# A change to a kernel

A Trainium2 kernel in raw Bass. Each change is traced through the code before it is run; then its result is given, and at the end why.

## The inputs

From the reference program:

~~~python
kernel_name = 'mk_prb_d2_jaxref_r8_9d579f'
~~~

The reference program's inputs, by name, type and shape:

~~~text
L0_attn_x: float32 [16, 512, 128]
L0_attn_ln1_g: float32 [128]
L0_attn_ln1_b: float32 [128]
L0_attn_Wq: float32 [128, 1024]
L0_attn_bq: float32 [1024]
L0_attn_Wk: float32 [128, 1024]
L0_attn_bk: float32 [1024]
L0_attn_Wv: float32 [128, 1024]
L0_attn_bv: float32 [1024]
L0_attn_Wg: float32 [128, 1024]
L0_attn_bg: float32 [1024]
L0_attn_decay_logit: float32 [16]
L0_attn_Wo: float32 [1024, 128]
L0_attn_bo: float32 [128]
L0_attn_ln2_g: float32 [128]
L0_attn_ln2_b: float32 [128]
L0_attn_W1: float32 [128, 512]
L0_attn_b1: float32 [512]
L0_attn_W2: float32 [512, 128]
L0_attn_b2: float32 [128]
L0_ffn_w1_w: float32 [512, 128]
L0_ffn_w1_s: float32 [512]
L0_ffn_w2_w: float32 [512, 128]
L0_ffn_w2_s: float32 [512]
L0_ffn_h1_w: float32 [512, 512]
L0_ffn_h1_s: float32 [512]
L0_ffn_h2_w: float32 [512, 512]
L0_ffn_h2_s: float32 [512]
L0_ffn_w3_w: float32 [128, 512]
L0_ffn_w3_s: float32 [128]
L1_attn_Wq: float32 [128, 128]
L1_attn_Wk: float32 [128, 128]
L1_attn_Wv: float32 [128, 256]
L1_attn_Wg: float32 [128, 256]
L1_attn_gk_w1: float32 [128, 16]
L1_attn_gk_w2: float32 [16, 128]
L1_attn_gk_b2: float32 [128]
L1_attn_g_norm_w: float32 [64]
L1_attn_Wo: float32 [256, 128]
L1_ffn_Wq: float32 [128, 128]
L1_ffn_bq: float32 [128]
L1_ffn_Wk: float32 [128, 128]
L1_ffn_bk: float32 [128]
L1_ffn_Wv: float32 [128, 128]
L1_ffn_bv: float32 [128]
L1_ffn_Wo: float32 [128, 128]
L1_ffn_bo: float32 [128]
L1_ffn_router_w: float32 [128, 1]
L1_ffn_router_b: float32 [1]
L1_ffn_W1: float32 [4, 128, 512]
L1_ffn_b1: float32 [4, 512]
L1_ffn_W2: float32 [4, 512, 128]
L1_ffn_b2: float32 [4, 128]
L1_ffn_ln1_g: float32 [128]
L1_ffn_ln1_b: float32 [128]
L1_ffn_ln2_g: float32 [128]
L1_ffn_ln2_b: float32 [128]
~~~

## The kernel

This version passes the check below. Parts that the changes do not touch are left out, as marked.

~~~python
from contextlib import ExitStack
import concourse.bass as bass
from concourse import mybir
P = 128
BATCH, SEQ = 16, 512
TILES = SEQ // P
EPS = 1e-5
BANK = 512
F32 = mybir.dt.float32
F32R = mybir.dt.float32r
I32 = mybir.dt.int32
ALU = mybir.AluOpType
ACT = mybir.ActivationFunctionType
AX = mybir.AxisListType
HEADS0, DH0 = 16, 64
FB0 = HEADS0 * DH0 // P
HID = 512 // P
A_QKVG, A_W1 = 0, 4 * FB0
A_S1 = A_W1 + HID
A_S2 = A_S1 + HID
A_H1 = A_S2 + HID
A_H2 = A_H1 + HID * HID
A_SPLIT = A_H2 + HID * HID
A_WO, A_W2, A_W3 = 0, FB0, FB0 + HID
A_PLAIN = A_W3 + HID
A_COLS = ["ln1_g", "ln1_b", "ln2_g", "ln2_b", "bvkgq", "b1", "s1", "s2", "h1s", "h2s", "decay"]
A_COLN = [1, 1, 1, 1, 4 * FB0, HID, HID, HID, HID, HID, FB0]
A_AT = {n: sum(A_COLN[:i]) for i, n in enumerate(A_COLS)}
A_NCOL = sum(A_COLN)
OUT_SCALE0 = 0.5 * DH0 ** -0.5
def prepare_weights(nc, name, raw_dram, split_hi, split_lo, chunks, bias_products=None, psum_bias=None, by_dim=(), base=0):
    widest = max(n for _, n, _ in chunks)
    with ExitStack() as ctx:
        raw = [ctx.enter_context(nc.sbuf_tensor(f"{name}_raw{i}", [P, widest * P], F32)) for i in range(2)]
        loaded = [ctx.enter_context(nc.semaphore(f"{name}_loaded{i}")) for i in range(2)]
        multiplied = ctx.enter_context(nc.semaphore(f"{name}_multiplied"))
        scaled = ctx.enter_context(nc.semaphore(f"{name}_scaled"))
        hi_done = ctx.enter_context(nc.semaphore(f"{name}_hi_done"))
        lo_done = ctx.enter_context(nc.semaphore(f"{name}_lo_done"))
        block = ctx.enter_context(nc.Block())
        @block.sync
        def _(sp):
            for i, (first, n, _) in enumerate(chunks):
                if i >= 2:
                    sp.wait_ge(lo_done, i - 1)
                sp.dma_start(raw[i % 2][:, 0:n * P], raw_dram[:, first * P:(first + n) * P]).then_inc(loaded[i % 2], 16)
        @block.tensor
        def _(pe):
            for i, (first, n, _) in enumerate(chunks):
                pe.wait_ge(loaded[i % 2], 16 * (i // 2 + 1))
                for blk, col, vec in bias_products or []:
                    if first <= blk < first + n:
                        w = raw[i % 2][:, (blk - first) * P:(blk - first + 1) * P]
                        nc.tensor.matmul(psum_bias[:, col:col + 1], w, vec, start=True, stop=True)
                pe.drain().then_inc(multiplied, 1)
        @block.scalar
        def _(act):
            for i, (first, n, scale) in enumerate(chunks):
                w = raw[i % 2][:, 0:n * P]
                act.wait_ge(loaded[i % 2], 16 * (i // 2 + 1))
                act.wait_ge(multiplied, i + 1)
                if scale is not None:
                    nc.scalar.activation(w, w, ACT.Copy, scale=scale).then_inc(scaled, 1)
                else:
                    act.drain().then_inc(scaled, 1)
        @block.vector
        def _(dve):
            for i, (first, n, _) in enumerate(chunks):
# ... lines 69 to 76 left out
                dve.wait_ge(scaled, i + 1)
                nc.vector.tensor_copy(hi, w).then_inc(hi_done, 1)
                dve.wait_ge(hi_done, i + 1)
                nc.vector.tensor_tensor(lo, w, hi.bitcast(F32), ALU.subtract).then_inc(lo_done, 1)
def counted(base, per, add):
    return max(add, 0) if isinstance(base, int) and base == 0 else base * per + add
def banks_in_turn(order, uses_of, ring):
    return {u: ring[n % len(ring)] for n, u in enumerate(u for step in order for u in uses_of(step))}
L_OF = {"P": 1, "M": 0, "T": -1, "X": -2}
# ... lines 86 to 118 left out
def layer0_uses(step):
    _, kind, i = step
    if kind in ("v", "k", "g", "q", "h1", "w1"):
        return [f"{kind}{i}"]
    if kind == "gate":
        return [f"gate_a{i}", f"gate_b{i}"]
    return {"xT": ["xT"], "yT": ["yT"], "hT": ["hT"]}.get(kind, ["w2"] if kind == "w2" and i == 0 else [])
def layer0_sequences(nc, psum, w_hi, w_lo, w_plain, col, bias, half_bias, decay, rows, ident, s1_half, s12_half, minus_half, eps,
                     d_x, d_x1, d_g1):
    with ExitStack() as ctx:
        def sb(name, shape, dt=F32):
            return ctx.enter_context(nc.sbuf_tensor("a_" + name, shape, dt))
        S = {}
        def sems(*names):
            for n in names:
                S[n] = ctx.enter_context(nc.semaphore("a_" + n))
        def cut(t):
            return slice(t * P, (t + 1) * P)
        def blk(w, i):
            return w[:, i * P:(i + 1) * P]
        OUTS = 4
# ... lines 140 to 147 left out
        x1 = sb("x1", [P, TILES, P])
# ... lines 149 to 173 left out
        g1_hi = sb("g1_hi", [P, HID, SEQ], F32R)
        g1_lo = sb("g1_lo", [P, HID, SEQ], F32R)
        ga = sb("ga", [P, HID, SEQ])
        TOK, RING = 7, (0, 1, 2, 3, 4, 5, 6)
# ... lines 178 to 182 left out
        def bank(u):
            return psum[:, bank_of[u], :]
# ... lines 185 to 190 left out
        FREE = {"xT": ("xT_lo", 1, 1), "yT": ("yT_lo", 1, 1), "hT": ("hT_lo", 1, 1), "w2": ("x1", 1, 1)}
# ... lines 192 to 199 left out
        def live(r):
            return [step for step in order if 0 <= r + L_OF[step[0]] < BATCH]
# ... lines 202 to 204 left out
        def run(eng, rounds):
            for r in range(-1, 3):
                rounds(0, r, live(r))
            with eng.Fori(3, BATCH - 1) as b:
                rounds(b, 0, order)
            for r in range(BATCH - 1, BATCH + 2):
                rounds(0, r, live(r))
        @block.sync
        def _(sp):
            def rounds(base, add, now):
                def upto(stage, per, k):
                    return counted(base, per, (add + L_OF[stage]) * per + k)
                def seq(d, stage):
                    s = base + (add + L_OF[stage])
                    return d[s] if isinstance(s, int) else d[bass.ds(s, 1)].rearrange("a p t d -> (a p) t d")
                for stage, kind, i in now:
# ... lines 221 to 226 left out
                    elif kind == "g1_st":
                        sp.wait_ge(S["g1_lo"], upto(stage, HID, HID))
                        for part, src in enumerate((g1_hi, g1_lo)):
                            sp.dma_start(seq(d_g1[part], stage), src[:, :, :].bitcast(F32)).then_inc(S["g1_out"], 16)
                    elif kind == "x1":
                        sp.wait_ge(S["x1"], upto(stage, 1, 1))
                        sp.dma_start(seq(x1_rows, stage), x1[:, :, :]).then_inc(S["x1_out"], 16)
            run(sp, rounds)
            sp.wait_ge(S["x1_out"], 16 * BATCH)
# ... lines 236 to 240 left out
                def upto(stage, per, k, back=0):
                    return counted(base, per, (add - back + L_OF[stage]) * per + k)
                def take(u):
                    here = [x for step in now for x in layer0_uses(step)]
                    here = here[:here.index(u)]
                    for back in range(3):
                        if back:
                            if not looped and add - back < -1:
                                return
                            here = [x for step in (order if looped else live(add - back)) for x in layer0_uses(step)]
                        same = [x for x in here if bank_of[x] == bank_of[u]]
                        if same:
                            s, per, k = FREE[same[-1]]
                            pe.wait_ge(S[s], upto(stage_of[same[-1]], per, k, back))
                            return
                def product(out, w_blocks, x_hi, x_lo):
                    last = 3 * len(w_blocks) - 1
                    n = 0
                    for k, w in enumerate(w_blocks):
                        for a, c in ((blk(w_hi, w), x_hi[k]), (blk(w_lo, w), x_hi[k]), (blk(w_hi, w), x_lo[k])):
                            mm = nc.tensor.matmul(out, a, c, start=(n == 0), stop=(n == last))
                            n += 1
                    return mm
                def turned(u, src):
                    for t in range(TILES):
                        mm = nc.tensor.transpose(bank(u)[:, cut(t)], src[:, t, :], ident[:, :])
                    return mm
# ... lines 268 to 327 left out
        def _(act):
            def rounds(base, add, now):
                def upto(stage, per, k):
                    return counted(base, per, (add + L_OF[stage]) * per + k)
                def turn_on(u):
                    stage = stage_of[u]
                    act.wait_ge(S[stage + "_filled"], upto(stage, len(uses[stage]), uses[stage].index(u) + 1))
                def h0_high(stage, i):
                    act.wait_ge(S["h0"], upto(stage, HID, i + 1))
                    nc.scalar.copy(h0_hi[:, i, :], h0[:, i % 2, :]).then_inc(S["h0_hi"], 1)
                for stage, kind, i in now:
# ... lines 339 to 348 left out
                    elif kind == "h1":
                        turn_on(f"h1{i}")
                        act.wait_ge(S["g1_lo"], upto(stage, HID, i - 1))
                        if i == 0:
                            act.wait_ge(S["g1_out"], upto(stage, 32, 0))
                        nc.scalar.activation(g1[:, i % 2, :], bank(f"h1{i}"), ACT.Gelu, scale=col("h1s", i))
                        nc.scalar.activation(g1_hi[:, i, :], bank(f"h1{i}"), ACT.Gelu, scale=col("h1s", i)).then_inc(S["g1"], 1)
                    elif kind == "xT":
                        turn_on("xT")
# ... lines 358 to 380 left out
        def _(dve):
            def rounds(base, add, now):
                def upto(stage, per, k):
                    return counted(base, per, (add + L_OF[stage]) * per + k)
                def turn_on(u):
                    stage = stage_of[u]
                    dve.wait_ge(S[stage + "_filled"], upto(stage, len(uses[stage]), uses[stage].index(u) + 1))
                def low(src, hi, dst, s):
                    nc.vector.tensor_tensor(dst, src, hi.bitcast(F32), ALU.subtract).then_inc(s, 1)
                for stage, kind, i in now:
                    if kind == "k":
# ... lines 392 to 472 left out
                    elif kind == "x1":
# ... lines 474 to 476 left out
                        nc.vector.tensor_tensor(x1[:, :, :], bank("w2").rearrange("p (t d) -> p t d", t=TILES), acc[:, :, :],
                                                ALU.add).then_inc(S["x1"], 1)
            run(dve, rounds)
        @block.gpsimd
        def _(pool):
            def rounds(base, add, now):
                def upto(stage, per, k):
                    return counted(base, per, (add + L_OF[stage]) * per + k)
                def wide(row):
                    return rows[:, row:row + 1, :].to_broadcast([P, TILES, P])
                for stage, kind, i in now:
# ... lines 488 to 514 left out
                    elif kind == "hn":
                        pool.wait_ge(S["x1"], upto(stage, 1, 0))
                        pool.wait_ge(S["xb2"], upto(stage, 1, 1))
                        nc.gpsimd.tensor_tensor(acc[:, :, :], x2[:, :, :], xr[:, :, :], ALU.add).then_inc(S["acc"], 1)
            run(pool, rounds)
HANDED = {}
def layer0(nc, d_x, d_split, d_plain, d_cols, d_rows, d_ident, d_x1):
    d_g1 = nc.dram_tensor("g1_scratch", (2, BATCH, P, HID, SEQ), F32, kind="Internal").ap()
    HANDED.update(split=d_split, plain=d_plain, cols=d_cols, rows=d_rows, g1=d_g1)
    with ExitStack() as ctx:
        def sb(name, shape, dt=F32):
            return ctx.enter_context(nc.sbuf_tensor("a_" + name, shape, dt))
        def sem(name):
            return ctx.enter_context(nc.semaphore("a_" + name))
# ... lines 529 to 541 left out
        psum = ctx.enter_context(nc.psum_tensor("a_psum", [P, 8, BANK], F32))
        def col(name, i=0):
            return cols[:, A_AT[name] + i:A_AT[name] + i + 1]
        def cols_of(name):
            return cols[:, A_AT[name]:A_AT[name] + dict(zip(A_COLS, A_COLN))[name]]
        with ExitStack() as c1:
            consts_in = c1.enter_context(nc.semaphore("a_consts_in"))
            consts_done = c1.enter_context(nc.semaphore("a_consts_done"))
            tanh_done = c1.enter_context(nc.semaphore("a_tanh_done"))
            block = c1.enter_context(nc.Block())
            @block.sync
            def _(sp):
                sp.dma_start(cols[:, :], d_cols).then_inc(consts_in, 16)
                sp.dma_start(rows[:, :, :], d_rows).then_inc(consts_in, 16)
                sp.dma_start(ident[:, :], d_ident).then_inc(consts_in, 16)
                sp.dma_start(w_plain[:, :], d_plain[:, 0:A_W3 * P]).then_inc(consts_in, 16)
            @block.scalar
            def _(act):
                act.wait_ge(consts_in, 64)
                nc.scalar.activation(decay[:, :], cols_of("decay"), ACT.Tanh, scale=0.5).then_inc(tanh_done, 1)
            @block.vector
            def _(dve):
                nc.vector.memset(minus_half[:, :], -0.5).then_inc(consts_done, 1)
                nc.vector.memset(eps[:, :], EPS).then_inc(consts_done, 1)
                dve.wait_ge(consts_in, 64)
                nc.vector.tensor_scalar(s1_half[:, :], cols_of("s1"), 0.5, None, ALU.mult).then_inc(consts_done, 1)
                dve.wait_ge(consts_done, 3)
                nc.vector.tensor_tensor(s12_half[:, :], s1_half[:, :], cols_of("s2"), ALU.mult).then_inc(consts_done, 1)
                wo = w_plain[:, A_WO * P:(A_WO + FB0) * P]
                nc.vector.tensor_scalar(wo, wo, OUT_SCALE0, None, ALU.mult).then_inc(consts_done, 1)
                dve.wait_ge(tanh_done, 1)
                nc.vector.tensor_scalar(decay[:, :], decay[:, :], 0.5, 0.5, ALU.mult, ALU.add).then_inc(consts_done, 1)
# ... lines 574 to 579 left out
        with ExitStack() as c2:
            bias_done = c2.enter_context(nc.semaphore("a_bias_done"))
            block = c2.enter_context(nc.Block())
            @block.vector
            def _(dve):
                nc.vector.tensor_tensor(bias[:, 0:4 * FB0], psum[:, 0, 0:4 * FB0], cols_of("bvkgq"), ALU.add).then_inc(bias_done, 1)
                nc.vector.tensor_tensor(bias[:, 4 * FB0:], psum[:, 0, 4 * FB0:4 * FB0 + HID], cols_of("b1"), ALU.add).then_inc(bias_done, 1)
                dve.wait_ge(bias_done, 2)
                nc.vector.tensor_scalar(half_bias[:, :], bias[:, 0:4 * FB0], 0.5, None, ALU.mult).then_inc(bias_done, 1)
        layer0_sequences(nc, psum, w_hi, w_lo, w_plain, col, bias, half_bias, decay, rows, ident, s1_half, s12_half, minus_half, eps,
                         d_x, d_x1, d_g1)
GH, GDK, GDV = 4, 32, 64
HEADS1, DH1 = 16, 8
ROWG, HPG = 4, 4
EXPERTS = 4
B_GQ, B_GK, B_VG = 0, 1, 2
B_MQ = B_VG + 2 * GH * GDV // P
B_MK, B_MV = B_MQ + 1, B_MQ + 2
B_W1 = B_MV + 1
B_GZ = B_W1
B_SPLIT = B_GZ + 1
D_W2, D_MWO = 0, EXPERTS * HID
B_MWO = 0
B_GWO = B_MWO + 1
B_PLAIN = B_GWO + GH * GDV // P
B_COLS = ["gk_b2", "bq", "bk", "bv", "b1", "g_norm", "router_b"]
B_COLN = [1, 1, 1, 1, EXPERTS * HID, GH * GDV // P, 1]
B_AT = {n: sum(B_COLN[:i]) for i, n in enumerate(B_COLS)}
B_NCOL = sum(B_COLN)
R_BO, R_RW, R_G1, R_B1, R_G2, R_B2 = range(6)
SPLIT_ROWS = 3 * DH1
QK_ROWS = SPLIT_ROWS + 1
OUT_OF = {"F0": 4, "F": 3, "A0": 2, "A1": 1, "B": 1, "B2": 0, "C": 0, "C2": -1}
H2_AT = (1, 2, 4, 6, 7, 8, 10, 11, 15, 17, 18, 20, 22, 23, 24, 25)
STEPS = TILES * HPG
PAIRS = 2 * STEPS
def attention_order():
    at = {p: [] for p in range(PAIRS)}
    def put(p, stage, kind, i=0):
        at[p].append((stage, kind, i))
    put(0, "C2", "xnb_ld")
    put(0, "B2", "mT", 1)
    put(0, "A1", "gz")
    put(1, "C2", "pv", STEPS - 1)
    put(1, "A1", "x1r_ld")
    put(2, "C2", "ao", HPG - 1)
    put(2, "B2", "vcopy", 1)
    put(2, "C", "Cld", 1)
    put(2, "B", "Bld", 1)
    put(3, "A1", "vg", 0)
    put(4, "A1", "gz2")
    put(4, "C2", "aoT", HPG - 1)
    put(4, "B2", "m_st", 1)
    put(5, "A1", "vg", 2)
    put(6, "C2", "aT")
    put(7, "A1", "eexp")
    put(8, "C2", "mwo")
    put(9, "A1", "gqk")
    put(10, "C2", "norm1")
    put(11, "A1", "mv")
    put(12, "A1", "kT")
    put(12, "A0", "front")
    put(13, "A1", "U")
    put(13, "C2", "xf_st")
    put(14, "A0", "front2")
    put(14, "A1", "A", 0)
    put(15, "A0", "xT")
    put(16, "A0", "xTlo")
    put(16, "A1", "A", 2)
    put(16, "A0", "xnb_st")
    put(17, "B", "mT", 0)
    put(18, "A0", "mqk")
    put(18, "B", "Cld", 0)
    put(19, "A0", "mqklo")
    put(19, "A1", "O", 0)
    put(19, "B", "m_st", 0)
    put(20, "A0", "qk_st")
    put(20, "A1", "vcopy", 0)
    put(21, "A1", "O", 1)
    put(21, "A0", "Bld", 0)
    put(22, "A1", "O2")
    put(24, "A1", "O3")
    put(26, "A1", "oT", 0)
    put(27, "A1", "oT", 1)
    put(29, "A1", "gwo")
    put(30, "A1", "r1_st")
    for n, p in enumerate(H2_AT):
        put(p, "F", "h2", n)
    put(18, "F", "x1p_ld")
    put(26, "F0", "g1_ld")
    put(26, "F", "gelu")
    put(28, "F", "w3", 0)
    put(30, "F", "w3", 1)
    put(31, "F", "x1")
    order = []
    for p in range(PAIRS):
        order += [("C", "score", p), ("B", "max", p)]
        if p >= 3 and p % 2:
            order.append(("C", "pv", (p - 3) // 2))
        if p % 8 == 2 and p > 8:
            order.append(("C", "ao", p // 8 - 1))
        if p % 8 == 4 and p > 8:
            order.append(("C", "aoT", p // 8 - 1))
        order += at[p]
    return order
ATTN_USES = {"xT": ["xT"], "gz": ["gz"], "gqk": ["gq", "gk"], "mqk": ["mq", "mk"], "kT": ["kT"], "U": ["U"],
             "gwo": ["gwo"], "mv": ["mv"], "aT": ["aT"], "mwo": ["mwo"]}
def ffn_uses(step):
    _, kind, i = step
    if kind == "h2" and i % HID == 0:
        return [f"h2{i // HID}"]
    return ["w3"] if kind == "w3" and i == 0 else []
def all_uses(step):
    return attention_uses(step) + ffn_uses(step)
def attention_uses(step):
    _, kind, i = step
    if kind in ("vg", "A"):
        return [f"{kind}{i}", f"{kind}{i + 1}"]
    if kind in ("O", "oT", "mT", "aoT"):
        return [f"{kind}{i}"]
    return ATTN_USES.get(kind, [])
MOE_OF = {"H": 1, "D": 0, "E": -1}
def experts_order():
    order = []
    for e in range(EXPERTS):
        for m in range(HID):
            order.append(("D", "w1", HID * e + m))
            if m == 1 and e:
                order.append(("D", "y", e - 1))
            if e == 0 and m == 0:
                order.append(("E", "end", 0))
            if e == 0 and m == 2:
# ... lines 712 to 726 left out
def experts_uses(step):
    _, kind, i = step
    if kind == "w1":
        return [f"w1{i}"]
    return {"hT": ["hT"], "maskT": ["maskT"], "b2": ["b2"]}.get(kind, [])
def attention(nc, psum, w_hi, w_lo, w_plain, col, qk_bias, ident, causal, bo_row, rows, minus_half, eps,
              f_hi, f_lo, f_w3, f_scale, d_x1, d_g1, d_full, d_stack, d_xnb, d_r1, d_xf):
    with ExitStack() as ctx:
        def sb(name, shape, dt=F32):
            return ctx.enter_context(nc.sbuf_tensor("c_" + name, shape, dt))
        S = {}
        def sems(*names):
            for n in names:
                S[n] = ctx.enter_context(nc.semaphore("c_" + n))
        def w_block(w, i, n=1):
            return w[:, i * P:(i + n) * P]
        def cut(t):
            return slice(t * P, (t + 1) * P)
        x1 = sb("x1", [P, TILES, P])
        g1_hi = sb("g1_hi", [P, HID, SEQ], F32R)
        g1_lo = sb("g1_lo", [P, HID, SEQ], F32R)
# ... lines 748 to 800 left out
        PV, SCORE, MAX, FFN, RING = 0, 2, 4, (1,), (6, 7)
# ... lines 802 to 805 left out
        def bank(u):
            return psum[:, bank_of[u], :]
# ... lines 808 to 813 left out
        sems("x1", "stats0", "mv0", "xn", "xT_lo", "qk_lo", "z_min", "logsig", "cum", "mid", "qkg", "gate", "u_tmp", "states", "a_ready",
             "o_ms", "o_n", "r1", "row_max", "den", "attn", "x2", "stats1", "mv1", "xh")
        sems("rs_step0", "rs0", "rs_step1", "rs1", "xnb", "h_scale", "h_blk", "vcopy", "o_rms", "o_g", "xg", "xf")
        FREE = {"xT": ("xT_lo", 1, 1), "gq": ("qkg", 2, 1), "gk": ("qkg", 2, 2), "gz": ("z_min", 1, 1),
# ... lines 818 to 825 left out
        def live(r):
            return [step for step in order if 0 <= r + OUT_OF[step[0]] < BATCH]
# ... lines 828 to 833 left out
        def run(eng, rounds):
            for r in range(-4, 2):
                rounds(0, r, live(r))
            with eng.Fori(2, BATCH - 4) as b:
                rounds(b, 0, order)
            for r in range(BATCH - 4, BATCH + 1):
                rounds(0, r, live(r))
        @block.sync
        def _(sp):
# ... lines 843 to 846 left out
            def rounds(base, add, now):
                def upto(stage, per, k):
                    return counted(base, per, (add + OUT_OF[stage]) * per + k)
                def seq(d, stage):
                    s = base + (add + OUT_OF[stage])
                    return d[s] if isinstance(s, int) else d[bass.ds(s, 1)].rearrange("a p t d -> (a p) t d")
                def stacked(stage, w, r0, n):
                    s = base + (add + OUT_OF[stage])
                    if isinstance(s, int):
                        return d_stack[s, w, r0:r0 + n, :, :]
                    return d_stack[bass.ds(s, 1), w, r0:r0 + n, :, :].rearrange("a d j s -> (a d) j s")
                for stage, kind, i in now:
# ... lines 859 to 863 left out
                    elif kind == "x1p_ld":
                        sp.wait_ge(S["x1_out"], upto(stage, 16, 0))
                        sp.dma_start(x1[:, :, :], seq(x1_rows, stage)).then_inc(S["x1p_in"], 16)
                    elif kind == "x1":
                        sp.wait_ge(S["x1"], upto(stage, 1, 1))
                        sp.dma_start(seq(full_rows, stage), x1[:, :, :]).then_inc(S["x1_out"], 16)
                    elif kind == "xnb_st":
                        sp.wait_ge(S["xnb"], upto(stage, 1, 1))
# ... lines 872 to 919 left out
        def _(pe):
            def rounds(base, add, now):
                looped = not isinstance(base, int)
                def upto(stage, per, k, back=0):
                    return counted(base, per, (add - back + OUT_OF[stage]) * per + k)
                def take(u, known=""):
                    here = [x for step in now for x in all_uses(step)]
                    here = here[:here.index(u)]
                    for back in range(3):
                        if back:
                            if not looped and add - back < -4:
                                return
                            here = [x for step in (order if looped else live(add - back)) for x in all_uses(step)]
                        same = [x for x in here if bank_of[x] == bank_of[u]]
                        if same:
                            s, per, k = FREE[same[-1]]
                            if s != known or back:
                                pe.wait_ge(S[s], upto(stage_of[same[-1]], per, k, back))
                            return
                def product(out, w, x_hi, x_lo):
                    hi, lo = w_block(w_hi, w), w_block(w_lo, w)
                    nc.tensor.matmul(out, hi, x_hi, start=True, stop=False)
                    nc.tensor.matmul(out, lo, x_hi, start=False, stop=False)
                    return nc.tensor.matmul(out, hi, x_lo, start=False, stop=True)
                def turned(out, w, width, t):
                    hi, lo = w_block(w_hi, w, width // P), w_block(w_lo, w, width // P)
                    nc.tensor.matmul(out, xT_hi[:, cut(t)], hi, start=True, stop=False)
                    nc.tensor.matmul(out, xT_hi[:, cut(t)], lo, start=False, stop=False)
                    return nc.tensor.matmul(out, xT_lo[:, cut(t)], hi, start=False, stop=True)
                for stage, kind, i in now:
                    filled = S.get(stage + "_filled")
                    if kind == "h2":
                        c, k = i // HID, i % HID
                        if i == 0:
                            pe.wait_ge(S["g1_in"], upto(stage, 32, 32))
                        if k == 0:
                            take(f"h2{c}")
                        hi, lo = w_block(f_hi, HID * c + k), w_block(f_lo, HID * c + k)
                        nc.tensor.matmul(bank(f"h2{c}"), hi, g1_hi[:, k, :], start=(k == 0), stop=False)
                        nc.tensor.matmul(bank(f"h2{c}"), lo, g1_hi[:, k, :], start=False, stop=False)
                        mm = nc.tensor.matmul(bank(f"h2{c}"), hi, g1_lo[:, k, :], start=False, stop=(k == HID - 1))
                        if k == HID - 1:
                            mm.then_inc(filled, 1)
                    elif kind == "w3":
                        if i == 0:
                            pe.wait_ge(S["g2"], upto(stage, HID, HID))
                            take("w3")
                        for t in (2 * i, 2 * i + 1):
                            for k in range(HID):
                                mm = nc.tensor.matmul(bank("w3")[:, cut(t)], h2g[:, k, cut(t)], w_block(f_w3, k),
                                                      start=(k == 0), stop=(k == HID - 1))
                        if i:
# ... lines 972 to 1019 left out
                    elif kind == "O":
# ... lines 1021 to 1034 left out
                        mm.then_inc(filled, 1)
                    elif kind == "oT":
                        if i == 0:
                            pe.wait_ge(S["o_g"], upto(stage, 1, 1))
                        take(f"oT{i}")
                        for t in range(TILES):
                            mm = nc.tensor.transpose(bank(f"oT{i}")[:, cut(t)], o_n[:, t, cut(i)], ident[:, :])
                        mm.then_inc(filled, 1)
                    elif kind == "gwo":
                        pe.wait_ge(S["o_f"], upto(stage, 2, 2))
                        take("gwo", "o_f")
                        for t in range(TILES):
                            for k in range(2):
                                mm = nc.tensor.matmul(bank("gwo")[:, cut(t)], o_f[:, k, cut(t)], w_block(w_plain, B_GWO + k),
                                                      start=(k == 0), stop=(k == 1))
                        mm.then_inc(filled, 1)
                    elif kind == "max":
                        if i % STEPS == 0:
                            pe.wait_ge(S[f"b_in{i // STEPS}"], upto(stage, 128, 128))
                        pe.wait_ge(S["row_max"], upto(stage, PAIRS, i))
                        j, t, g2 = i // 8, i // 2 % TILES, i % 2
                        for x in range(2):
                            r = slice(32 * (2 * g2 + x), 32 * (2 * g2 + x) + SPLIT_ROWS)
                            mm = nc.tensor.matmul(psum[:, MAX + x, :], bq[r, j, cut(t)], bk[r, j, :], start=True, stop=True)
                        mm.then_inc(S["max_filled"], 1)
                    elif kind == "mT":
                        pe.wait_ge(S["row_max"], upto(stage, PAIRS, STEPS * (i + 1)))
                        take(f"mT{i}")
                        for t in range(TILES):
                            mm = nc.tensor.transpose(bank(f"mT{i}")[0:8, cut(t)], row_max[:, t, 8 * i:8 * i + 8], ident[:, :])
                        mm.then_inc(filled, 1)
                    elif kind == "score":
# ... lines 1067 to 1071 left out
                        pe.wait_ge(S["exp"], upto(stage, PAIRS, i))
                        j, kb, g2 = i // 8, i // 2 % TILES, i % 2
                        for x in range(2):
                            r = slice(32 * (2 * g2 + x), 32 * (2 * g2 + x) + QK_ROWS)
# ... lines 1076 to 1101 left out
                    elif kind == "mwo":
                        pe.wait_ge(S["attn_f"], upto(stage, 1, 1))
                        take("mwo")
                        for t in range(TILES):
                            mm = nc.tensor.matmul(bank("mwo")[:, cut(t)], attn_f[:, cut(t)], w_block(w_plain, B_MWO),
                                                  start=True, stop=True)
                        mm.then_inc(filled, 1)
            run(pe, rounds)
        @block.scalar
        def _(act):
            def rounds(base, add, now):
                def upto(stage, per, k):
                    return counted(base, per, (add + OUT_OF[stage]) * per + k)
                def turn_on(u):
                    stage = stage_of[u]
                    act.wait_ge(S[stage + "_filled"], upto(stage, len(uses[stage]), uses[stage].index(u) + 1))
                for stage, kind, i in now:
                    if kind == "h2" and i % HID == HID - 1:
                        c = i // HID
                        turn_on(f"h2{c}")
                        nc.scalar.copy(h2g[:, c, :], bank(f"h2{c}")).then_inc(S["g2_raw"], 1)
                    elif kind == "gelu":
                        act.wait_ge(S["g2_raw"], upto(stage, HID, HID))
                        for c in range(HID):
                            nc.scalar.activation(h2g[:, c, :], h2g[:, c, :], ACT.Gelu, scale=f_scale[:, c:c + 1]).then_inc(S["g2"], 1)
                    elif kind == "xT":
                        act.wait_ge(S["A1_filled"], upto(stage, len(uses["A1"]), uses["A1"].index("mv") + 1 - len(uses["A1"])))
                        turn_on("xT")
                        nc.scalar.copy(xT_hi[:, :], bank("xT")).then_inc(S["xT_hi"], 1)
# ... lines 1131 to 1167 left out
                    elif kind == "oT":
                        turn_on(f"oT{i}")
                        nc.scalar.copy(o_f[:, i, :], bank(f"oT{i}")).then_inc(S["o_f"], 1)
                    elif kind == "mv":
                        turn_on("mv")
# ... lines 1173 to 1196 left out
        def _(dve):
# ... lines 1198 to 1204 left out
            def rounds(base, add, now):
                def upto(stage, per, k):
                    return counted(base, per, (add + OUT_OF[stage]) * per + k)
                def turn_on(u):
                    stage = stage_of[u]
                    dve.wait_ge(S[stage + "_filled"], upto(stage, len(uses[stage]), uses[stage].index(u) + 1))
                def norm_stats(stage, which, src):
                    for t in range(TILES):
                        ins = nc.vector.bn_stats(stats[:, which, t, :], src[:, t, :])
                    ins.then_inc(S[f"stats{which}"], 1)
                    dve.wait_ge(S[f"stats{which}"], upto(stage, 1, 1))
                    nc.vector.memset(wait_carrier[:, :], 0.0)
                    for t in range(TILES):
                        ins = nc.vector.bn_aggr(mv[:, which, t, :], stats[:, which, t, :])
                    ins.then_inc(S[f"mv{which}"], 1)
                def norm_scale(stage, which, src, dst):
                    dve.wait_ge(S[f"rs{which}"], upto(stage, 1, 1))
                    for t in range(TILES):
                        ins = nc.vector.tensor_scalar(dst[:, t, :], src[:, t, :], mv[:, which, t, 0:1], rs[:, which, 1, t:t + 1],
                                                      ALU.subtract, ALU.mult)
                    return ins
                for stage, kind, i in now:
                    if kind == "x1":
                        turn_on("w3")
                        dve.wait_ge(S["x1p_in"], upto(stage, 16, 16))
                        nc.vector.tensor_tensor(x1[:, :, :], bank("w3").rearrange("p (t d) -> p t d", t=TILES), x1[:, :, :],
                                                ALU.add).then_inc(S["x1"], 1)
                    elif kind == "front":
                        dve.wait_ge(S["x1"], upto(stage, 1, 1))
                        norm_stats(stage, 0, x1)
                    elif kind == "front2":
                        dve.wait_ge(S["xnb"], upto(stage, 1, 0))
                        norm_scale(stage, 0, x1, xn).then_inc(S["xn"], 1)
                    elif kind == "xTlo":
                        dve.wait_ge(S["xT_hi"], upto(stage, 1, 1))
# ... lines 1240 to 1289 left out
                    elif kind == "A":
                        for h in (i, i + 1):
                            turn_on(f"A{h}")
                            nc.vector.tensor_tensor(a_sb[:, h, :].rearrange("p (t d) -> p t d", t=TILES),
                                                    bank(f"A{h}").rearrange("p (t d) -> p t d", t=TILES),
                                                    causal[:, :].unsqueeze(1).to_broadcast([P, TILES, P]), ALU.mult).then_inc(S["a_ready"], 1)
                    elif kind == "O2":
                        dve.wait_ge(S["o_ready"], upto(stage, 2, 2))
                        nc.vector.tensor_reduce(o_ms[:, 0, :], o_n[:, :, :].rearrange("p t (h d) -> p (t h) d", d=GDV), AX.X,
                                                ALU.add).then_inc(S["o_ms"], 1)
                        dve.wait_ge(S["o_ms"], upto(stage, 2, 1))
                        nc.vector.tensor_scalar(o_ms[:, 1, :], o_ms[:, 0, :], 1.0 / GDV, EPS, ALU.mult, ALU.add).then_inc(S["o_ms"], 1)
                    elif kind == "O3":
                        dve.wait_ge(S["o_rms"], upto(stage, 1, 1))
                        nc.vector.tensor_tensor(o_n[:, :, :].rearrange("p t (h d) -> p (t h) d", d=GDV),
                                                o_sb[:, :, :].rearrange("p t (h d) -> p (t h) d", d=GDV),
                                                o_ms[:, 2, :].unsqueeze(2).to_broadcast([P, TILES * GH, GDV]), ALU.mult).then_inc(S["o_n"], 1)
                    elif kind == "gwo":
                        turn_on("gwo")
                        dve.wait_ge(S["x1r_in"], upto(stage, 16, 16))
                        dve.wait_ge(S["r1_out"], upto(stage, 16, 0))
                        nc.vector.tensor_tensor(r1[:, :, :], bank("gwo").rearrange("p (t d) -> p t d", t=TILES), x1r[:, :, :],
                                                ALU.add).then_inc(S["r1"], 1)
                    elif kind == "max":
                        j, t, g2 = i // 8, i // 2 % TILES, i % 2
                        dve.wait_ge(S["max_filled"], upto(stage, PAIRS, i + 1))
                        at = 8 * (j // 2) + 4 * g2 + j % 2
                        nc.vector.tensor_reduce(row_max[:, t, at:at + 3:2], psum[:, MAX:MAX + 2, :], AX.X,
                                                ALU.max).then_inc(S["row_max"], 1)
                    elif kind == "aoT":
                        turn_on(f"aoT{i}")
                        dve.wait_ge(S["attn"], upto(stage, HPG, i))
                        a = bank(f"aoT{i}").rearrange("p (t g d) -> p t g d", t=TILES, g=ROWG)
                        nc.vector.reciprocal(den[:, :, :], a[:, :, :, DH1]).then_inc(S["den"], 1)
# ... lines 1324 to 1342 left out
                def upto(stage, per, k):
                    return counted(base, per, (add + OUT_OF[stage]) * per + k)
                def root(stage, which):
                    pool.wait_ge(S[f"mv{which}"], upto(stage, 1, 1))
                    nc.gpsimd.tensor_tensor(rs[:, which, 0, :], mv[:, which, :, 1], eps[:, :], ALU.add).then_inc(S[f"rs_step{which}"], 1)
                    pool.wait_ge(S[f"rs_step{which}"], upto(stage, 1, 1))
                    nc.gpsimd.tensor_tensor(rs[:, which, 1, :], rs[:, which, 0, :], minus_half[:, 0:TILES],
                                            ALU.pow).then_inc(S[f"rs{which}"], 1)
                def wide(row):
                    return rows[:, row:row + 1, :].to_broadcast([P, TILES, P])
# ... lines 1353 to 1393 left out
def experts(nc, psum, d_split, d_plain, col, ident, expert_b2, rows, minus_half, eps, d_xf, d_r1, d_out):
    with ExitStack() as ctx:
        def sb(name, shape, dt=F32):
            return ctx.enter_context(nc.sbuf_tensor("d_" + name, shape, dt))
# ... lines 1398 to 1401 left out
        S = {}
        def sems(*names):
            for n in names:
                S[n] = ctx.enter_context(nc.semaphore("d_" + n))
        def w_block(w, i, n=1):
            return w[:, i * P:(i + n) * P]
        def cut(t):
            return slice(t * P, (t + 1) * P)
# ... lines 1410 to 1426 left out
        Y, RING = (0, 1), (2, 3, 4, 5, 6, 7)
# ... lines 1428 to 1431 left out
        def bank(u):
            return psum[:, bank_of[u], :]
# ... lines 1434 to 1438 left out
        FREE = {"hT": ("hT_lo", 1, 1), "maskT": ("mask_t", 1, 1), "b2": ("acc0", 1, 1)}
        FREE |= {f"w1{i}": ("hid", EXPERTS * HID, i + 1) for i in range(EXPERTS * HID)}
        def live(r):
            return [step for step in order if 0 <= r + MOE_OF[step[0]] < BATCH]
# ... lines 1443 to 1446 left out
        def run(eng, rounds):
            for r in range(-1, 2):
                rounds(0, r, live(r))
            with eng.Fori(2, BATCH - 2, 2) as b:
                rounds(b, 0, order)
                rounds(b, 1, order)
            for r in range(BATCH - 2, BATCH + 1):
                rounds(0, r, live(r))
# ... lines 1455 to 1457 left out
                def upto(stage, per, k):
                    return counted(base, per, (add + MOE_OF[stage]) * per + k)
                def seq(d, stage):
                    s = base + (add + MOE_OF[stage])
                    return d[s] if isinstance(s, int) else d[bass.ds(s, 1)].rearrange("a p t d -> (a p) t d")
# ... lines 1463 to 1476 left out
        def _(pe):
            def rounds(base, add, now):
                looped = not isinstance(base, int)
                def upto(stage, per, k, back=0):
                    return counted(base, per, (add - back + MOE_OF[stage]) * per + k)
                def take(u, known=""):
                    here = [x for step in now for x in experts_uses(step)]
                    here = here[:here.index(u)]
                    for back in range(3):
                        if back:
                            if not looped and add - back < -1:
                                return
                            here = [x for step in (order if looped else live(add - back)) for x in experts_uses(step)]
                        same = [x for x in here if bank_of[x] == bank_of[u]]
                        if same:
                            s, per, k = FREE[same[-1]]
                            if s != known or back:
                                pe.wait_ge(S[s], upto(stage_of[same[-1]], per, k, back))
                            return
                for stage, kind, i in now:
# ... lines 1497 to 1515 left out
                    elif kind == "w1":
# ... lines 1517 to 1522 left out
                        nc.tensor.matmul(bank(f"w1{i}"), lo, hT_hi[:, n, :], start=False, stop=False)
                        nc.tensor.matmul(bank(f"w1{i}"), hi, hT_lo[:, n, :], start=False, stop=True).then_inc(S["D_filled"], 1)
                    elif kind == "y":
                        if i == 0 and not looped:
# ... lines 1527 to 1538 left out
                def upto(stage, per, k):
                    return counted(base, per, (add + MOE_OF[stage]) * per + k)
# ... lines 1541 to 1555 left out
                def upto(stage, per, k):
                    return counted(base, per, (add + MOE_OF[stage]) * per + k)
                def turn_on(u):
                    dve.wait_ge(S["H_filled"], upto("H", len(uses["H"]), uses["H"].index(u) + 1))
# ... lines 1560 to 1633 left out
                def upto(stage, per, k):
                    return counted(base, per, (add + MOE_OF[stage]) * per + k)
                def wide(row):
                    return rows[:, row:row + 1, :].to_broadcast([P, TILES, P])
# ... lines 1638 to 1653 left out
def clear_released(nc):
    used = sorted(nc.released_uncleared_semaphores)
    with nc.Block() as block:
        @block.gpsimd
        def _(pool):
            while used:
                n = next((k for k in range(len(used)) if used[k] != used[0] + k), len(used))
                pool.sem_clear(range(used[0], used[0] + n))
                del used[:n]
def layer1(nc, d_x1, d_split, d_plain, d_cols, d_rows, d_ident, d_causal, d_gk, d_b2, d_qk, d_mrow, d_out):
    d_stack = nc.dram_tensor("stack_scratch", (BATCH, 2, P, HPG, SEQ), F32, kind="Internal").ap()
    clear_released(nc)
    d_full = nc.dram_tensor("x1_full_scratch", (BATCH, SEQ, P), F32, kind="Internal").ap()
    d_xnb = nc.dram_tensor("xnb_scratch", (BATCH, SEQ, P), F32, kind="Internal").ap()
    d_r1 = nc.dram_tensor("r1_scratch", (BATCH, SEQ, P), F32, kind="Internal").ap()
    d_xf = nc.dram_tensor("xf_scratch", (BATCH, SEQ, P), F32, kind="Internal").ap()
    with ExitStack() as ctx:
        def sb(name, shape, dt=F32):
            return ctx.enter_context(nc.sbuf_tensor("b_" + name, shape, dt))
# ... lines 1673 to 1684 left out
        psum = ctx.enter_context(nc.psum_tensor("b_psum", [P, 8, BANK], F32))
        def col(name, i=0):
            return cols[:, B_AT[name] + i:B_AT[name] + i + 1]
        def w_block(w, i, n=1):
            return w[:, i * P:(i + n) * P]
        with ExitStack() as c1:
            gk = c1.enter_context(nc.sbuf_tensor("b_gk", [16, 2, P], F32))
            bv_wide = c1.enter_context(nc.sbuf_tensor("b_bv_wide", [P, P], F32))
            gz = c1.enter_context(nc.sbuf_tensor("b_gz", [P, P], F32))
            ins_done = c1.enter_context(nc.semaphore("b_consts_in"))
            set_done = c1.enter_context(nc.semaphore("b_set_done"))
            wide_done = c1.enter_context(nc.semaphore("b_wide_done"))
            mm_done = c1.enter_context(nc.semaphore("b_mm_done"))
            fold_done = c1.enter_context(nc.semaphore("b_fold_done"))
            block = c1.enter_context(nc.Block())
            @block.sync
            def _(sp):
                for dst, src in ((cols[:, :], d_cols), (rows[:, :, :], d_rows), (ident[:, :], d_ident),
                                 (causal[:, :], d_causal), (gk[:, :, :], d_gk), (expert_b2[:, :], d_b2),
                                 (w_plain[:, :], d_plain[:, D_MWO * P:])):
                    sp.dma_start(dst, src).then_inc(ins_done, 16)
                at = B_AT["bq"]
                for g in range(ROWG):
                    for j in range(HPG):
                        sp.dma_start(qk_bias[32 * g + j:32 * g + 32:HPG, :],
                                     d_cols[32 * g + DH1 * j:32 * g + DH1 * j + DH1, at:at + 2]).then_inc(ins_done, 16)
                sp.wait_ge(ins_done, (7 + ROWG * HPG) * 16)
            @block.vector
            def _(dve):
# ... lines 1714 to 1723 left out
                dve.wait_ge(fold_done, 1)
                nc.vector.tensor_copy(w_block(w_hi, B_GZ), gz[:, :]).then_inc(fold_done, 1)
                dve.wait_ge(fold_done, 2)
                nc.vector.tensor_tensor(w_block(w_lo, B_GZ), gz[:, :], w_block(w_hi, B_GZ).bitcast(F32),
                                        ALU.subtract).then_inc(fold_done, 1)
            @block.tensor
            def _(pe):
                pe.wait_ge(wide_done, 1)
                nc.tensor.matmul(psum[:, 0, 0:P], bv_wide[:, :], w_block(w_plain, B_MWO), start=True, stop=True).then_inc(mm_done, 1)
                nc.tensor.matmul(psum[:, 1, 0:P], gk[:, 0, :], gk[:, 1, :], start=True, stop=True).then_inc(mm_done, 1)
        prepare_weights(nc, "b", d_split, w_hi, w_lo,
                        [(0, B_MQ, None), (B_MQ, 2, None), (B_MV, 1, None)], by_dim=(B_MQ,))
        with ExitStack() as c2:
            f_hi = c2.enter_context(nc.sbuf_tensor("b_f_hi", [P, HID * HID * P], F32R))
            f_lo = c2.enter_context(nc.sbuf_tensor("b_f_lo", [P, HID * HID * P], F32R))
            f_w3 = c2.enter_context(nc.sbuf_tensor("b_f_w3", [P, HID * P], F32))
            f_scale = c2.enter_context(nc.sbuf_tensor("b_f_scale", [P, HID], F32))
            prepare_weights(nc, "f", HANDED["split"], f_hi, f_lo, [(A_H2, 8, None), (A_H2 + 8, 8, None)], base=A_H2)
            with ExitStack() as c3:
                w3_row = c3.enter_context(nc.sbuf_tensor("b_w3_row", [P, P], F32))
                w3_in = c3.enter_context(nc.semaphore("b_w3_in"))
                w3_done = c3.enter_context(nc.semaphore("b_w3_done"))
                block = c3.enter_context(nc.Block())
                @block.sync
                def _(sp):
                    for dst, src in ((f_w3[:, :], HANDED["plain"][:, A_W3 * P:]), (w3_row[:, :], HANDED["rows"][:, 2, :]),
                                     (f_scale[:, :], HANDED["cols"][:, A_AT["h2s"]:A_AT["h2s"] + HID])):
                        sp.dma_start(dst, src).then_inc(w3_in, 16)
                    sp.wait_ge(w3_in, 48)
                @block.vector
                def _(dve):
                    dve.wait_ge(w3_in, 48)
                    for k in range(HID):
                        nc.vector.tensor_tensor(w_block(f_w3, k), w_block(f_w3, k), w3_row[:, :], ALU.mult).then_inc(w3_done, 1)
            attention(nc, psum, w_hi, w_lo, w_plain, col, qk_bias, ident, causal, bo_row, rows, minus_half, eps,
                      f_hi, f_lo, f_w3, f_scale, d_x1, HANDED["g1"], d_full, d_stack, d_xnb, d_r1, d_xf)
        experts(nc, psum, d_split, d_plain, col, ident, expert_b2, rows, minus_half, eps, d_xf, d_r1, d_out)
def kernel(**inputs):
# ... lines 1762 to 1765 left out
    def blocks(w):
        k, m = w.shape
        return w.reshape(k // P, P, m // P, P).transpose(1, 2, 0, 3).reshape(P, -1)
    def col(v):
        return v.reshape(-1, P).T
    def wide(vs):
        return np.stack(vs)[None].repeat(P, 0)
# ... lines 1773 to 1776 left out
    def by_group(w):
        return w.reshape(-1, HPG, ROWG, DH1).transpose(0, 2, 1, 3).reshape(w.shape)
    arrays = {
# ... lines 1780 to 1790 left out
        "in_b_cols": np.concatenate([col(v) for v in (
            l["gk_b2"], by_group(m["bq"]), by_group(m["bk"]), m["bv"], m["b1"], np.tile(l["g_norm_w"], GH))]
# ... lines 1793 to 1801 left out
    d = {n: nc.dram_tensor(n, v.shape, F32, kind="ExternalInput").ap() for n, v in arrays.items()}
    x1 = nc.dram_tensor("x1_scratch", (BATCH, SEQ, P), F32, kind="Internal").ap()
    qk = nc.dram_tensor("qk_scratch", (2, 2, P, SEQ), F32, kind="Internal").ap()
    mrow = nc.dram_tensor("max_scratch", (2, HEADS1, SEQ), F32, kind="Internal").ap()
    out = nc.dram_tensor("out_0", (BATCH, SEQ, P), F32, kind="ExternalOutput").ap()
# ... lines 1807 to 1812 left out
~~~

## The check

Each version is built for the chip and then run in the instruction-level simulator with its race detector on. The run must end, and the outputs must be finite and agree with the reference within bounds. A version can fail by a data race, a semaphore race, a deadlock, NaN or inf, wrong values, a read of memory that it has not written, or a refusal by the build. The simulator fills memory that was never written with NaN and refuses most reads of bytes that still belong to an earlier tile. The race detector takes semaphore waits and drains, with what follows from them, as order. Queue order serves between TensorE's matmuls and transposes, except in the row-tile case below; on another engine it does not order a compute instruction's write after an earlier compute instruction's read, whatever the distance. It also counts as data races, when nothing orders them, two engines on one PSUM bank and 32-partition quadrant, reads included; two matmuls from different row tiles of one tiling mode into one bank and quadrant; and two Pool instructions in which different Q7 cores both read or both write the same 16 partitions, the cores being counted from each operand's start partition. A wait on an engine's compute instruction covers its earlier compute instructions. Most reads of SBUF or PSUM bytes last written under another tensor's name are refused, padding included.

## Change 1, to the kernel above

~~~diff
--- before.py
+++ after.py
@@ -609,8 +609,8 @@
 R_BO, R_RW, R_G1, R_B1, R_G2, R_B2 = range(6)
 SPLIT_ROWS = 3 * DH1
 QK_ROWS = SPLIT_ROWS + 1
-OUT_OF = {"F0": 4, "F": 3, "A0": 2, "A1": 1, "B": 1, "B2": 0, "C": 0, "C2": -1}
-H2_AT = (1, 2, 4, 6, 7, 8, 10, 11, 15, 17, 18, 20, 22, 23, 24, 25)
+OUT_OF = {"F0": 4, "F": 3, "A0": 2, "A1": 1, "B": 1, "B2": 0, "C": 0, "A1r": 0, "C2": -1}
+H2_AT = (2, 6, 7, 10, 13, 15, 17, 19)
 STEPS = TILES * HPG
 PAIRS = 2 * STEPS
 def attention_order():
@@ -621,16 +621,17 @@
     put(0, "B2", "mT", 1)
     put(0, "A1", "gz")
     put(1, "C2", "pv", STEPS - 1)
-    put(1, "A1", "x1r_ld")
     put(2, "C2", "ao", HPG - 1)
     put(2, "B2", "vcopy", 1)
     put(2, "C", "Cld", 1)
     put(2, "B", "Bld", 1)
     put(3, "A1", "vg", 0)
+    put(3, "A1r", "r1_st")
     put(4, "A1", "gz2")
     put(4, "C2", "aoT", HPG - 1)
     put(4, "B2", "m_st", 1)
     put(5, "A1", "vg", 2)
+    put(5, "A1", "x1r_ld")
     put(6, "C2", "aT")
     put(7, "A1", "eexp")
     put(8, "C2", "mwo")
@@ -650,27 +651,26 @@
     put(17, "B", "mT", 0)
     put(18, "A0", "mqk")
     put(18, "B", "Cld", 0)
+    put(18, "F", "x1p_ld")
     put(19, "A0", "mqklo")
-    put(19, "A1", "O", 0)
     put(19, "B", "m_st", 0)
     put(20, "A0", "qk_st")
     put(20, "A1", "vcopy", 0)
+    put(21, "A0", "Bld", 0)
+    put(21, "F", "gelu")
+    put(21, "A1", "O", 0)
     put(21, "A1", "O", 1)
-    put(21, "A0", "Bld", 0)
-    put(22, "A1", "O2")
-    put(24, "A1", "O3")
-    put(26, "A1", "oT", 0)
-    put(27, "A1", "oT", 1)
-    put(29, "A1", "gwo")
-    put(30, "A1", "r1_st")
+    put(22, "F0", "g1_ld")
+    put(23, "A1", "O2")
+    put(24, "F", "w3", 0)
+    put(25, "A1", "O3")
+    put(26, "F", "w3", 1)
+    put(27, "F", "x1")
+    put(28, "A1", "oT", 0)
+    put(29, "A1", "oT", 1)
+    put(31, "A1", "gwo")
     for n, p in enumerate(H2_AT):
         put(p, "F", "h2", n)
-    put(18, "F", "x1p_ld")
-    put(26, "F0", "g1_ld")
-    put(26, "F", "gelu")
-    put(28, "F", "w3", 0)
-    put(30, "F", "w3", 1)
-    put(31, "F", "x1")
     order = []
     for p in range(PAIRS):
         order += [("C", "score", p), ("B", "max", p)]
@@ -686,8 +686,8 @@
              "gwo": ["gwo"], "mv": ["mv"], "aT": ["aT"], "mwo": ["mwo"]}
 def ffn_uses(step):
     _, kind, i = step
-    if kind == "h2" and i % HID == 0:
-        return [f"h2{i // HID}"]
+    if kind == "h2" and i % 2 == 0:
+        return [f"h2{i // 2}"]
     return ["w3"] if kind == "w3" and i == 0 else []
 def all_uses(step):
     return attention_uses(step) + ffn_uses(step)
@@ -949,16 +949,17 @@
                 for stage, kind, i in now:
                     filled = S.get(stage + "_filled")
                     if kind == "h2":
-                        c, k = i // HID, i % HID
+                        c = i // 2
                         if i == 0:
                             pe.wait_ge(S["g1_in"], upto(stage, 32, 32))
-                        if k == 0:
+                        if i % 2 == 0:
                             take(f"h2{c}")
-                        hi, lo = w_block(f_hi, HID * c + k), w_block(f_lo, HID * c + k)
-                        nc.tensor.matmul(bank(f"h2{c}"), hi, g1_hi[:, k, :], start=(k == 0), stop=False)
-                        nc.tensor.matmul(bank(f"h2{c}"), lo, g1_hi[:, k, :], start=False, stop=False)
-                        mm = nc.tensor.matmul(bank(f"h2{c}"), hi, g1_lo[:, k, :], start=False, stop=(k == HID - 1))
-                        if k == HID - 1:
+                        for k in (i % 2 * 2, i % 2 * 2 + 1):
+                            hi, lo = w_block(f_hi, HID * c + k), w_block(f_lo, HID * c + k)
+                            nc.tensor.matmul(bank(f"h2{c}"), hi, g1_hi[:, k, :], start=(k == 0), stop=False)
+                            nc.tensor.matmul(bank(f"h2{c}"), lo, g1_hi[:, k, :], start=False, stop=False)
+                            mm = nc.tensor.matmul(bank(f"h2{c}"), hi, g1_lo[:, k, :], start=False, stop=(k == HID - 1))
+                        if i % 2:
                             mm.then_inc(filled, 1)
                     elif kind == "w3":
                         if i == 0:
@@ -1052,7 +1053,7 @@
                         if i % STEPS == 0:
                             pe.wait_ge(S[f"b_in{i // STEPS}"], upto(stage, 128, 128))
                         pe.wait_ge(S["row_max"], upto(stage, PAIRS, i))
-                        j, t, g2 = i // 8, i // 2 % TILES, i % 2
+                        j, t, g2 = i // 8, i // 2 % TILES, 1 - i % 2
                         for x in range(2):
                             r = slice(32 * (2 * g2 + x), 32 * (2 * g2 + x) + SPLIT_ROWS)
                             mm = nc.tensor.matmul(psum[:, MAX + x, :], bq[r, j, cut(t)], bk[r, j, :], start=True, stop=True)
@@ -1116,8 +1117,8 @@
                     stage = stage_of[u]
                     act.wait_ge(S[stage + "_filled"], upto(stage, len(uses[stage]), uses[stage].index(u) + 1))
                 for stage, kind, i in now:
-                    if kind == "h2" and i % HID == HID - 1:
-                        c = i // HID
+                    if kind == "h2" and i % 2:
+                        c = i // 2
                         turn_on(f"h2{c}")
                         nc.scalar.copy(h2g[:, c, :], bank(f"h2{c}")).then_inc(S["g2_raw"], 1)
                     elif kind == "gelu":
@@ -1311,7 +1312,7 @@
                         nc.vector.tensor_tensor(r1[:, :, :], bank("gwo").rearrange("p (t d) -> p t d", t=TILES), x1r[:, :, :],
                                                 ALU.add).then_inc(S["r1"], 1)
                     elif kind == "max":
-                        j, t, g2 = i // 8, i // 2 % TILES, i % 2
+                        j, t, g2 = i // 8, i // 2 % TILES, 1 - i % 2
                         dve.wait_ge(S["max_filled"], upto(stage, PAIRS, i + 1))
                         at = 8 * (j // 2) + 4 * g2 + j % 2
                         nc.vector.tensor_reduce(row_max[:, t, at:at + 3:2], psum[:, MAX:MAX + 2, :], AX.X,
~~~

### Trace

1. The diff in order.
- `OUT_OF` gains `"A1r": 0`; `H2_AT` shrinks from 16 to 8 entries.
- `x1r_ld` goes from 1 to 5. `r1_st` goes from ("A1", 30) to ("A1r", 3) of the next round.
- O 0 goes from 19 to 21, after vcopy 0; O2 to 23, O3 to 25, oT to 28/29, gwo to 31.
- gelu goes from 26 to 21, `g1_ld` from 26 to 22, w3 to 24/26, F x1 to 27. `x1p_ld` stays at 18.
- `ffn_uses` and the PE and ACT h2 steps work on half a column block per step (bank 1, g1_hi/g1_lo, h2g, g2_raw).
- PE and DVE "max" use g2 = 1 - i % 2 (bq/bk rows, banks 4 and 5, row_max columns).

2. h2 counting. Steps are n = 0..7 at 2, 6, 7, 10, 13, 15, 17, 19. n=0 gives c=0, k=0,1; n=1 gives c=0, k=2,3 and the increment; n=7 gives c=3, k=2,3. `start=(k == 0)` is true only on the first matmul of the block and `stop` only on the last. `ffn_uses` names h20..h23 at n=0,2,4,6, so F still has five uses, and F_filled still rises once per use. ACT acts on odd n with c = i//2, after the PE increment. Every pair (c,k) occurs once. The contraction is complete.

3. Can bank 1 be overwritten early? FFN = (1,), so each h2 block takes the bank after its predecessor, and h20 after the previous round's w3. The FREE entries for F are left out, but they are keyed on u and the set of u is unchanged. In the printed `take`, h20 looks back one round and finds w3, whose consumer is DVE x1, now at 27. That lies before position 2 of the next round.

4. h2g. Does the ACT copy of the next sequence overwrite what w3 still reads? Copy c=0 follows `turn_on("h20")`, an F_filled value raised by a matmul queued after both w3 steps, and matmuls complete in order. The PE had also waited `S["g2"]` at HID before w3, so the earlier gelu reads are covered. Within a round, gelu at 21 follows the copy at 19 and waits g2_raw = 4 more; w3 0 at 24 waits g2. This closes.

5. g1 load at 22. h2's last read is at 19, where it was 25 against 26. The wait of `g1_ld` is left out. It issues after the last h2 in the round in both versions, and the F_filled numbering has not changed. h2 n=0 waits `upto(stage, 32, 32)`, all of both DMAs. The load's target is used next round at position 2, so the earlier load only adds room.

6. x1 buffer. x1p_ld at 18 waits x1_out of all earlier sequences; on SP, Cld 18 and x1p_ld keep their order, after xnb_st at 16. DVE x1 at 27 waits F_filled for w3 and x1p_in. The store at 27 waits `S["x1"]`. front of the same sequence runs next round at 12 and waits x1. The next x1p_ld waits the store. No two DMAs on x1_out or x1p_in overlap.

7. r1 store in stage A1r. Sequence s has gwo in round s-1 and r1_st in round s with `add + 0`, so the same s. `live` admits s = 0..15 in rounds 0..15, and run covers -4..16. In the loop, `base + 0` takes the same path as stage C, also offset 0. The line of r1_st is left out, but `upto` and `seq` go through OUT_OF[stage]. DVE gwo of s+1 waits `r1_out` at 16(s+1); that store is issued at position 3 of round s, and gwo is at 31 of the same round. r1 is protected, no cycle arises, and only one store is in flight.

8. x1r. gwo reads x1r at 31 of one round, and the load at 5 of the next overwrites it. Was the old protection the r1 wait in r1_st at 30? SP now issues r1_st at 3 before x1r_ld at 5, so the same order survives even if x1r_ld itself carries no wait. Its consumer gwo waits x1r_in at 31. For the DRAM source, the store for s is in round s-3, so the margin grows.

9. Ring banks 6, 7. Uses per round: mT1, gz, vg0, vg1, aoT3, vg2, vg3, aT, mwo, gq, gk, mv, aoT0, kT, U, A0, A1, xT, A2, A3, mT0, mq, mk, aoT1, O0, O1, aoT2, oT0, oT1, gwo: thirty, so parity holds. New assignments: mq 7, mk 6, aoT1 7, O0 6, O1 7, aoT2 6, oT0 7, oT1 6, gwo 7, then mT1 6, gz 7. `take` computes the predecessor: O0 after mk (released near 19), O1 after aoT1 (20), aoT2 after O0, oT0 after O1, oT1 after aoT2, mT1 after oT1 of the round before. All releases lie earlier in the common order, so no cycle. `take("gwo", "o_f")` skips its wait when the predecessor frees by o_f; that is now oT0, and the preceding wait o_f = 2 covers it. The internals of O (lines 1021 to 1034) are left out.

10. O chain. O 21, O2 23, O3 25, oT 28/29, gwo 31 keep their relative order, with each consumer's semaphore unchanged. o_f is rewritten by ACT after a fill that the PE queues after the previous gwo. uses["A1"] keeps its order, so the mv index used by ACT xT is the same.

11. Flipped max. PE step i=0 reads rows 64 and 96 into banks 4 and 5; DVE reduces them into at = 4, columns 4 and 6. i=1 reads rows 0 and 32 into columns 0 and 2. Both sides flip, so the column still matches its head. Do row tiles collide in one bank? Step i+1 uses other row tiles on banks 4 and 5, but `pe.wait_ge(S["row_max"], upto(stage, PAIRS, i))` places it after the reduce that followed the previous fill. Score writes banks 2 and 3, so concurrent score and max tiles never share a bank.

12. Max readiness. At i = 0 and 16 the PE waits b_in for 128, all eight DMAs of a half, hence every row group. mT0 at 17 waits 16 reduces, mT1 waits 32; both halves of each (j,t) pair are inside those counts. DVE max 0 of the next round writes columns 4 and 6 while mT1 reads 8..15.

13. Deadlock over the new order: PE w3 at 24 needs ACT gelu at 21; DVE x1 at 27 needs PE at 26; SP r1_st at 3 needs DVE at 31 of the round before. Each wait points backwards in the common order.

14. Weighing: no fault appears in the printed lines. The riskiest new access is the x1r load after the late gwo, closed by the order r1_st 3 then x1r_ld 5 if r1_st still waits r1; next is the row tile flip, closed by the row_max wait. Residual risk sits in the left-out waits of g1_ld, r1_st and O. The forecast is a pass.

Verdict before the run: it passes the check (chance of passing: 85 in 100).

### Result

The version passed the check. It also gave the right result on a Trainium2 chip.

## Why change 1 passed

A near version failed with a data race:

~~~text
RaceCondition: Single-core race (core 0)
READ(c_x1r) without proper synchronization with prior op WRITE(c_x1r) that updates c_x1r_in to 32, but this READ only waited on c_x1r_in >= 16. The prior op is SDMA packets on HWDGE queue of SP (qSPDynamicHW) engines 0,1,2,3,4,5,6,7,8,9,10,11,12,13,14,15 (#235 on engine 0).
Prior Instruction I-4130 :  SP DMACopy wait:S[c_x1_out]>=32 out=[dt.float32@c_x1r_set:[[512, 128], [128, 4], [1, 128]]] in=[dt.float32@x1_full_scratch_set+65536:[[128, 128], [16384, 4], [1, 128]]] queue=qSPDynamicHW mode=Copy oob_is_err=True cce_op=AluOpType.bypass single_packet=False ant_dge_precooked=True  update:S[c_x1r_in]+=16
[cut]
~~~

From that version to this one:

~~~diff
--- before.py
+++ after.py
@@ -622,5 +622,4 @@
     put(0, "A1", "gz")
     put(1, "C2", "pv", STEPS - 1)
-    put(1, "A1", "x1r_ld")
     put(2, "C2", "ao", HPG - 1)
     put(2, "B2", "vcopy", 1)
@@ -633,4 +632,5 @@
     put(4, "B2", "m_st", 1)
     put(5, "A1", "vg", 2)
+    put(5, "A1", "x1r_ld")
     put(6, "C2", "aT")
     put(7, "A1", "eexp")
~~~

The place that could most easily break is `x1r`. DVE `gwo`, now at position 31, reads it, and SP reloads it early in the next round. Before the change `put(30, "A1", "r1_st")` stood behind `gwo` at 29 and ahead of the next `x1r_ld` at 1. Its wait is left out; likely it is on `S["r1"]`, which the DVE add that reads `x1r` raises. The change moves the store to `put(3, "A1r", "r1_st")`, and `"A1r": 0` keeps it on the same sequence one round later. `put(5, "A1", "x1r_ld")` then keeps the reload behind the store on SP.

The near version left the reload at 1, ahead of the store. Its message shows the reload I-4130 carrying only `wait:S[c_x1_out]>=32`. Its source offset 65536 is sequence 1, and it raises `c_x1r_in` to 32. The reader "only waited on c_x1r_in >= 16", which is sequence 0; likely it is `gwo`, the printed DVE reader of `x1r`. Nothing then ordered that read before the overwrite. Moving the load from 1 to 5 is the only difference.

The rule comes from the check and the message: when a compute engine reads a buffer, its reload needs a wait or an explicit drain, or what follows from them, that covers the last read. The DMA page of the Trainium skill places any semaphore wait on the issuing sequencer before dispatch, so a wait in the earlier SP step also holds back the later load.

The trace in hindsight. The forecast was right. Step 8 decided it: it asked whether the reload lacks a wait of its own and closed on SP issuing `r1_st` at 3 before `x1r_ld` at 5. The near run confirms that doubt: the reload's printed wait is on `c_x1_out` alone. Recounted: thirty ring uses, five F uses, columns 4 and 6 for `max` 0, and `r1_out` at 16(s+1) all hold. 

Several steps, among them 3, 5, 7, 8, 9, 10, 11 and 12, rested in part on left-out lines: the `g1_ld` and `r1_st` waits, the bank assignment and some FREE entries, the inside of `O`, the score writes, and the `Bld` loads. The pass leaves no race detected in those places; the left-out lines themselves stay unseen.

To carry over. When a store is moved across the round boundary in a pipelined schedule, check which later load on the same queue relied on that store's wait for its buffer's last read, and whether the load still comes after it.
